# A change to a kernel

A Trainium2 kernel in Tile. Each change is traced through the code before it is run; then its result is given, and at the end why.

## The inputs

From the reference program:

~~~python
kernel_name = 'mk_cond_seq_d2_seqx_r4_a9ae1b'
~~~

The reference program's inputs, by name, type and shape:

~~~text
x: float32 [4, 512, 512]
itok_B_17_1546: int32 [4]
itok_B_1_2: int32 [4]
_lenS: int32 [4]
L0_cond_Wq: float32 [512, 512]
L0_cond_Wk: float32 [512, 512]
L0_cond_Wv: float32 [512, 512]
L0_cond_Wp: float32 [512, 512]
L0_cond_bp: float32 [512]
L0_cond_cW1: float32 [512, 2048]
L0_cond_cb1: float32 [2048]
L0_cond_cW2: float32 [2048, 512]
L0_cond_cb2: float32 [512]
L0_cond_mW1: float32 [1024, 2048]
L0_cond_mb1: float32 [2048]
L0_cond_mW2: float32 [2048, 512]
L0_cond_mb2: float32 [512]
L1_cond_W_down: float32 [3, 512, 256]
L1_cond_b_down: float32 [3, 256]
L1_cond_W_up: float32 [3, 256, 512]
L1_cond_b_up: float32 [3, 512]
L1_cond_ln_w: float32 [3, 512]
L1_cond_ln_b: float32 [3, 512]
~~~

## The kernel

This version passes the check below. Parts that the changes do not touch are left out, as marked.

~~~python
from contextlib import ExitStack
import concourse.bass as bass
import concourse.tile as tile
from concourse import mybir
from concourse.masks import make_identity
from concourse._compat import with_exitstack
F32 = mybir.dt.float32
I32 = mybir.dt.int32
AF = mybir.ActivationFunctionType
ALU = mybir.AluOpType
AX = mybir.AxisListType
PSUM = bass.MemoryType.PSUM
DRAM = bass.MemoryType.DRAM
@with_exitstack
def kernel_body(
    ctx: ExitStack,
    tc: tile.TileContext,
    x: bass.AP,
    codes: bass.AP,
    stream: bass.AP,
    Wq: bass.AP,
    Wk: bass.AP,
    Wv: bass.AP,
    Wp: bass.AP,
    bp: bass.AP,
# ... lines 26 to 40 left out
):
    nc = tc.nc
    B, T, V = x.shape
    HID = cW1.shape[1]
    E, _, BN = W_down.shape
    P = 128
    NT = T // P
    NV = V // P
    NH = HID // P
    NB = BN // P
    HH = HID // 2
    SCALE = float(V) ** -0.5
    EPS = 1e-5
    FIRST_C = (2, 1, 5, 6, 7, 3, 4)
    FIRST = (1, 5, 6, 7, 2, 3, 4)
    SECOND = (3, 1, 5, 6, 7, 2, 4)
    const = ctx.enter_context(tc.tile_pool(name="const", bufs=1))
    small = ctx.enter_context(tc.tile_pool(name="small", bufs=4))
    spill = ctx.enter_context(tc.tile_pool(name="spill", bufs=1, space=DRAM))
    psum = ctx.enter_context(tc.tile_pool(name="psum", bufs=8, space=PSUM))
    def bank(name):
        return psum.tile([P, 512], F32, tag="bank", name=name)
    hidden = [const.tile([P, 8, 512], F32, name=f"hidden{i}") for i in range(4)]
    big = [hidden[i // 2][:, 4 * (i % 2) : 4 * (i % 2) + 4, :] for i in range(8)]
    cms = [const.tile([P, 4, 512], F32, name=f"cms{i}") for i in range(2)]
    mod = [const.tile([P, 4, 512], F32, name=f"mod{i}") for i in range(2)]
    wide = const.tile([P, 8, 512], F32, name="wide")
    slot = [wide[:, 4 * i : 4 * i + 4, :].rearrange("p c n -> p (c n)") for i in range(2)]
    slot += [const.tile([P, 2048], F32, name=f"slot{i}") for i in range(2, 8)]
    wslot = [const.tile([P, 2048], F32, name=f"wslot{i}") for i in range(4)]
    part = const.tile([P, 4, 512], F32, name="part")
    first = const.tile([P, 2, 512], F32, name="first")
    evacs = [0]
    def evacuate(dst, src):
        evacs[0] += 1
        if evacs[0] % 2:
            i = nc.vector.tensor_copy(dst, src)
            if evacs[0] < 20:
                tc.keep_in_program_order(i)
        else:
            nc.scalar.copy(dst, src)
    def weight(engines, src, dst):
        w = dst.rearrange("p (c n) -> p c n", c=4)
        n = 4 // len(engines)
        rows = src.rearrange("(h c p) n -> h p c n", c=n, p=P)
        for i, eng in enumerate(engines):
            eng.dma_start(out=w[:, n * i : n * (i + 1), :], in_=rows[i])
        return w
    def quarters(src, dst, eng):
        w = dst.rearrange("p (c n) -> p c n", c=4)
        for r, k in QUARTERS:
            rows, columns = slice(256 * r, 256 * r + 256), slice(256 * k, 256 * k + 256)
            eng.dma_start(
                out=w[:, 2 * r : 2 * r + 2, columns],
                in_=src[rows, columns].rearrange("(c p) n -> p c n", p=P),
            )
        return w
    QUARTERS = ((0, 0), (0, 1), (1, 0), (1, 1))
    wq = quarters(Wq, slot[0], nc.sync)
    wk = quarters(Wk, slot[1], nc.scalar)
    ident = const.tile([P, P], F32, name="ident")
    make_identity(nc, ident)
    def load_x(b, eng, dst):
        eng.dma_start(out=dst, in_=x[b].rearrange("(t p) v -> p t v", p=P))
        return dst
    def rows_of(t):
        return t.rearrange("p (c n) -> p c n", c=4)
    def load_squares(src, dst, eng):
        squares = src.rearrange("(i r) (d a c) -> a r d i c", r=32, a=4, c=32)
        for a in range(4):
            tc.keep_in_program_order(eng.dma_start(
                out=dst[32 * a : 32 * a + 32].rearrange("p d (i c) -> p d i c", c=32),
                in_=squares[a],
            ))
        return dst
    x_places = (big[0], big[1], rows_of(slot[6]), rows_of(slot[7]))
    x_rows = [load_x(b, nc.sync, x_places[b]) for b in range(2)]
    wp = weight((nc.sync, nc.sync), Wp, slot[3])
    wv = load_squares(Wv, rows_of(slot[2]), nc.sync)
    x_squares = []
    bias_src = (bp, cb1, cb2, mb1, mb2)
    counts = [v.shape[0] // P for v in bias_src]
    nbias = sum(counts)
    bias_rows = const.tile([nbias, P], F32, name="bias_rows")
    at = 0
    for v, n in zip(bias_src, counts):
        nc.gpsimd.dma_start(
            out=bias_rows[at : at + n, :], in_=v.rearrange("(c p) -> c p", p=P)
        )
        at += n
    bias = const.tile([P, nbias], F32, name="bias")
    def load_bias():
        bias_ps = bank("bias_ps")
        nc.tensor.transpose(bias_ps[:, :nbias], bias_rows, ident[:nbias, :nbias])
        nc.vector.tensor_copy(bias, bias_ps[:, :nbias])
    starts = [sum(counts[:i]) for i in range(len(counts))]
    bp_c, cb1_c, cb2_c, mb1_c, mb2_c = (
        bias[:, s : s + n] for s, n in zip(starts, counts)
    )
    pos_i = const.tile([P, NV], I32, name="pos_i")
    nc.gpsimd.iota(pos_i, pattern=[[P, NV]], base=0, channel_multiplier=1)
    code_i = const.tile([P, B], I32, name="code_i")
    nc.gpsimd.dma_start(out=code_i, in_=codes.partition_broadcast(P))
    str_i = const.tile([P, B], I32, name="str_i")
    nc.gpsimd.dma_start(out=str_i, in_=stream.partition_broadcast(P))
    eps = const.tile([P, 1], F32, name="eps")
    nc.vector.memset(eps, EPS)
    touched = const.tile([P, 1], F32, name="touched")
    nc.scalar.copy(touched, eps)
    zeros = const.tile([P, P], F32, name="zeros")
    nc.vector.memset(zeros, 0.0)
    idle_ps = bank("idle_ps")
    for _ in range(8):
        nc.tensor.matmul(idle_ps[:, :P], lhsT=zeros, rhs=zeros, start=True, stop=True)
    def weight_sums(a11, a12, a21, a22, s1, s2, s3, s4, eng=None):
        eng = eng or nc.gpsimd
        eng.tensor_tensor(s1, a21, a22, ALU.add)
        eng.tensor_tensor(s2, s1, a11, ALU.subtract)
        eng.tensor_tensor(s3, a11, a21, ALU.subtract)
        eng.tensor_tensor(s4, a12, s2, ALU.subtract)
    def token_sums(b11, b12, b21, b22, t1, t2, t3, t4, eng=None, pinned=False):
        eng = eng or nc.vector
        for out_, one, two in ((t1, b12, b11), (t2, b22, t1), (t3, b22, b12), (t4, b21, t2)):
            i = eng.tensor_tensor(out_, one, two, ALU.subtract)
            if pinned:
                tc.keep_in_program_order(i)
    def flat(t):
        return t.rearrange("p c n -> p (c n)")
# ... lines 169 to 172 left out
    c1_outer = [spill.tile([P, 3, 2, 2, 256], F32, name=f"c1_outer{u}") for u in range(2)]
    c1_inner = {
        (p, u): spill.tile([P, n], F32, name=f"c1_inner_{p}_{u}")
# ... lines 176 to 178 left out
    def load_c1(u):
        for m in range(2):
            raw = slot[4 + m].rearrange("p (c h n) -> p c h n", c=4, h=2)
            for h in range(2):
                at = h * HH + m * 512 + u * 256
                nc.gpsimd.dma_start(
                    out=raw[:, :, h, :],
                    in_=cW1[:, at : at + 256].rearrange("(c p) n -> p c n", p=P),
                )
    def expand_c1(u, then):
        raw = [t.rearrange("p (c h n) -> p c h n", c=4, h=2) for t in slot[4:6]]
        to = slot[1][:, 1024:].rearrange("p (k n) -> p k n", k=4)
        inner_sums = [to[:, k] for k in range(4)]
        weight_sums(
            raw[0][:, 0, 0, :], raw[0][:, 1, 0, :], raw[1][:, 0, 0, :], raw[1][:, 1, 0, :], *inner_sums
        )
        nc.gpsimd.dma_start(out=c1_inner[1, u], in_=slot[1][:, 1024:])
        yield
        spaces = (slot[1][:, :1024], flat(part)[:, :1024], flat(part)[:, 1024:], flat(first))
        sums = [t.rearrange("p (m c n) -> p m c n", m=2, c=2) for t in spaces]
        for m in range(2):
# ... lines 200 to 206 left out
        nc.gpsimd.dma_start(out=outer[:, 2048:], in_=flat(first))
        yield
        s1 = sums[0]
        weight_sums(s1[:, 0, 0, :], s1[:, 0, 1, :], s1[:, 1, 0, :], s1[:, 1, 1, :], *inner_sums)
        nc.gpsimd.dma_start(out=c1_inner[5, u], in_=slot[1])
        yield
    def c1_plain(p, g, m):
        k, o = C1_PLAIN[p]
        at = o * HH + m * 512 + g * 256
        return cW1[k * 256 : (k + 1) * 256, at : at + 256].rearrange("(c p) n -> p c n", p=P)
    def expand_c1_late(raws, sums):
        units = [(p, u) for p in C1_KEPT for u in range(2)]
        def block_of(i):
            return raws[i % 4].rearrange("p (m c n) -> p m c n", m=2, c=2)
        def load(i):
            p, u = units[i]
            raw = block_of(i)
            if p in C1_SUM:
                nc.gpsimd.dma_start(out=raw, in_=c1_outer[u][:, C1_SUM[p]])
            else:
                for m in range(2):
                    nc.gpsimd.dma_start(out=raw[:, m], in_=c1_plain(p, u, m))
        def begin():
            for i in range(min(4, len(units))):
                load(i)
        def rest():
            for i, (p, u) in enumerate(units):
                raw = block_of(i)
                to = sums[i % 4].rearrange("p (k n) -> p k n", k=4)
                weight_sums(
                    raw[:, 0, 0], raw[:, 0, 1], raw[:, 1, 0], raw[:, 1, 1],
                    *(to[:, k] for k in range(4)),
                )
                if i + 4 < len(units):
                    load(i + 4)
                nc.gpsimd.dma_start(out=c1_inner[p, u], in_=sums[i % 4])
                yield
        return begin, rest()
    PLAIN = {1: (0, 0), 2: (1, 0), 4: (1, 1)}
    def kept(name, units):
        return {
            (p, u): spill.tile([P, 1024 if p in PLAIN else 2048], F32, name=f"{name}_{p}_{u}")
            for p in range(1, 8)
            for u in range(units)
        }
# ... lines 252 to 254 left out
    def block(t):
        return t.rearrange("p (c n) -> p c n", c=4)
    def sums_of(t):
        return t.rearrange("p (k c n) -> p k c n", k=4, c=2)
    def inner_sums(a, to):
        s = sums_of(to)
        weight_sums(
            a[:, 0:2, :P], a[:, 2:4, :P], a[:, 0:2, P:], a[:, 2:4, P:],
            s[:, 0], s[:, 1], s[:, 2], s[:, 3],
        )
# ... lines 265 to 277 left out
    def expand(unit, raw, pairs, last, then):
        src, is_first, dst, u = unit
# ... lines 280 to 285 left out
        def tt(out_, a, b, op):
            nc.gpsimd.tensor_tensor(out_, a, b, op)
        def keep(p, t):
            nc.gpsimd.dma_start(out=dst[p, u], in_=t)
# ... lines 290 to 292 left out
        def plain(*blocks):
            for p, a, t in blocks:
                inner_sums(a, t[:, 1024:])
                keep(p, t[:, 1024:])
                yield
        def fourth(s4, t):
            inner_sums(s4, t[:, 1024:])
            nc.gpsimd.dma_start(out=block(dst[3, u][:, :1024]), in_=s4)
            nc.gpsimd.dma_start(out=dst[3, u][:, 1024:], in_=t[:, 1024:])
            yield
        def full(*sums):
            for p, t in sums:
                inner_sums(block(t[:, :1024]), t[:, 1024:])
                keep(p, t)
                yield
        if last is not None:
            yield from plain((2, a12, one), (1, a11, three), (4, a22, two))
            tt(block(last), a12, s2, ALU.subtract)
            then()
            yield from full((5, one), (7, three), (6, two))
            yield from fourth(block(last), one)
        else:
            yield from plain((2, a12, one))
            tt(a12, a12, s2, ALU.subtract)
            yield from fourth(a12, three)
            yield from plain((1, a11, two), (4, a22, one))
            then()
            yield from full((5, one), (7, three), (6, two))
    def expand_all(units, raw, pairs, last, end=None):
        if last is None:
            load_raw(*units[0][:2], units[0][3], raw)
        for n, unit in enumerate(units):
            def then():
                if n + 1 < len(units):
                    load_raw(*units[n + 1][:2], units[n + 1][3], raw)
                elif end is not None:
                    end()
            yield from expand(unit, raw, pairs, last, then)
    m1_units = [(mW1, True, m1_kept, u) for u in range(4)]
    m2_units = [(mW2, False, m2_kept, u) for u in range(2)]
    def expansion():
        c2_units = [(cW2, False, c2_kept, u) for u in range(2)]
        load_c1(0)
        yield from expand_c1(0, lambda: load_c1(1))
        yield from expand_c1(1, lambda: load_raw(cW2, False, 0, slot[4:6]))
        constants()
        yield from expand_all(
            c2_units + m1_units, slot[4:6], (flat(part), slot[3], slot[1]), flat(first)
        )
    def late_expansion():
        spaces = (flat(mod[0]), flat(mod[1]), slot[0])
        quarters = lambda tiles: [t[:, at : at + 1024] for t in tiles for at in (0, 1024)]
        begin, rest = expand_c1_late(quarters(slot[6:8]), quarters(spaces[:2]))
        yield from expand_all(m2_units, slot[6:8], spaces, None, begin)
        yield from rest
    def inner_weights(src, is_first, store, p, u):
        w = next_weights()
        if p not in PLAIN:
            nc.sync.dma_start(out=w, in_=store[p, u])
        else:
            h, o = PLAIN[p]
            a = block(w[:, :1024])
            if is_first:
                at = o * HH + u * 256
                nc.sync.dma_start(
                    out=a,
                    in_=src[h * V : (h + 1) * V, at : at + 256].rearrange("(c p) n -> p c n", p=P),
                )
            else:
                for i in range(2):
                    at = h * HH + i * HH // 2 + u * 256
                    nc.sync.dma_start(
                        out=a[:, 2 * i : 2 * i + 2, :],
                        in_=src[at : at + 256, o * 256 : o * 256 + 256].rearrange(
                            "(c p) n -> p c n", p=P
                        ),
                    )
            nc.sync.dma_start(out=w[:, 1024:], in_=store[p, u])
        a, s = block(w[:, :1024]), sums_of(w[:, 1024:])
        return {
# ... lines 373 to 375 left out
    def steps(gen, n):
        for _ in range(n):
            next(gen, None)
    expanding = expansion()
    def transposed(get, dst, finish=None):
        begin_transposed(get, dst, finish)()
    def begin_transposed(get, dst, finish=None):
# ... lines 383 to 388 left out
        def end():
            for d in range(4):
                if finish is None:
                    evacuate(dst[:, d, :], ps[d])
                else:
                    finish(d, ps[d])
        return end
    def chunks(t):
        return lambda c: t[:, c, :]
    def into(t):
        return lambda d, ps: evacuate(t[:, d, :], ps)
    w_qk, w_vp = cms
    pos = const.tile([P, NV], F32, name="pos")
    code = const.tile([P, B], F32, name="code")
    ex = const.tile([P, B], F32, name="ex")
    wrap = const.tile([P, B], F32, name="wrap")
    ex_v = const.tile([P, B], F32, name="ex_v")
    ex_bn = const.tile([P, B], F32, name="ex_bn")
    idx_e = const.tile([P, B], I32, name="idx_e")
    idx_d = const.tile([P, B, NV], I32, name="idx_d")
    idx_u = const.tile([P, B, NB], I32, name="idx_u")
    target = const.tile([P, B, NV], F32, name="target")
# ... lines 411 to 426 left out
    def add(dst, a, b):
        nc.vector.tensor_tensor(dst, a, b, ALU.add)
    def block_operands(v0, v1, space, pinned=False):
        t12, t34 = (t.rearrange("p (k c) n -> p k c n", k=2) for t in space)
        b11, b12, b21, b22 = v0[:, 0:2, :], v1[:, 0:2, :], v0[:, 2:4, :], v1[:, 2:4, :]
        t1, t2, t3, t4 = t12[:, 0], t12[:, 1], t34[:, 0], t34[:, 1]
        token_sums(b11, b12, b21, b22, t1, t2, t3, t4, pinned=pinned)
        return {1: b11, 2: b21, 3: b22, 4: t4, 5: t1, 6: t2, 7: t3}
    def minus(out_, one, two):
        nc.vector.tensor_tensor(out_, one, two, ALU.subtract)
    def second_operand(v0, v1, space):
        t12, t34 = (t.rearrange("p (k c) n -> p k c n", k=2) for t in space)
        t1, t2, t3, t4 = t12[:, 0], t12[:, 1], t34[:, 0], t34[:, 1]
        def take(half, at, ps, beside=None):
            c, n = at
            into_ = slice(2 * half + c.start, 2 * half + c.stop)
            nc.scalar.copy(v1[:, into_, n], ps)
            if half == 0:
                minus(t1[:, c, n], ps, v0[:, into_, n])
            else:
                minus(t2[:, c, n], ps, t1[:, c, n])
                minus(t3[:, c, n], ps, v1[:, c, n])
            if beside is not None:
                beside()
            if half == 1:
# ... lines 452 to 457 left out
    temps = [0]
    def seven(rows, matmuls, keep, order, then=None, copy=nc.scalar.copy, at=None):
        w, x, y, c1, c15 = ([None] * rows for _ in range(5))
        def space():
            temps[0] += 1
            k = temps[0] % 4
            return wslot[3][:, 512 * k : 512 * k + 512] if at is None else at[:, k, :]
        for p in order:
            for r in range(rows):
# ... lines 467 to 472 left out
                if p == 1:
                    c1[r] = space()
                    copy(c1[r], ps)
                elif p == 5:
                    c15[r] = space()
# ... lines 478 to 493 left out
    def pair_product(lhs, rhs, out, bias_c=None, beside=None, then=None, at=None):
        def matmuls(p, r, ps, first_):
            for c in range(2):
                nc.tensor.matmul(
                    ps,
                    lhsT=lhs[p][:, c, r * P : (r + 1) * P],
                    rhs=rhs[p][:, c, :],
                    start=(first_ and c == 0),
                    stop=(c == 1),
                    skip_group_check=True,
                )
        def keep(r, place, ps):
            o, k = place
            dst = out[k][:, 2 * o + r, :]
            if bias_c is None:
                nc.scalar.copy(dst, ps)
            else:
                nc.scalar.activation(dst, ps, AF.Identity, bias=bias_c[:, 2 * o + r : 2 * o + r + 1])
            if beside is not None:
                beside(r, place, ps)
        seven(2, matmuls, keep, (1, 2, 5, 6, 7, 4, 3), then, at=at)
    def halves(t):
        return t[:, 0:2, :256], t[:, 2:4, :256], t[:, 0:2, 256:], t[:, 2:4, 256:]
    def left_operand(t, s):
        a11, a12, a21, a22 = halves(t)
        s1, s2, s3, s4 = (s[:, k] for k in range(4))
        return {1: a11, 2: a12, 3: s4, 4: a22, 5: s1, 6: s2, 7: s3}
    def left_sums(t, s):
        with tc.high_priority():
            weight_sums(*halves(t), *(s[:, k] for k in range(4)))
    def right_operand(t, s):
        b11, b21, b12, b22 = halves(t)
        t1, t2, t3, t4 = (s[:, k] for k in range(4))
        return {1: b11, 2: b21, 3: b22, 4: t4, 5: t1, 6: t2, 7: t3}
    def right_from_psum(t, s, copy=True):
        t1, t2, t3, t4 = (s[:, k] for k in range(4))
        def finish(d, ps):
            if copy:
                nc.scalar.copy(t[:, d, :], ps)
            c = d % 2
            if d < 2:
                minus(t1[:, c], ps[:, 256:], t[:, c, :256])
            else:
                minus(t2[:, c], ps[:, 256:], t1[:, c])
                minus(t3[:, c], ps[:, 256:], t[:, c, 256:])
                minus(t4[:, c], ps[:, :256], t2[:, c])
        return finish
    def small_product(
        lhs, rhs, keep, then=None, copy=nc.scalar.copy, order=(1, 5, 6, 2, 7, 3, 4)
    ):
        def matmuls(p, _, ps, first_):
            v = ps.rearrange("p (j n) -> p j n", j=2)
            for j in range(2):
                for c in range(2):
                    nc.tensor.matmul(
                        v[:, j, :],
                        lhsT=lhs[p][:, c, j * P : (j + 1) * P],
                        rhs=rhs[p][:, c, :],
                        start=(first_ and j == 0 and c == 0),
                        stop=(c == 1),
                        skip_group_check=True,
                    )
        seven(
            1, matmuls, lambda _, place, ps: keep(*place, ps.rearrange("p (j n) -> p j n", j=2)),
            order, then, copy,
        )
    def sums_in(t):
        return t.rearrange("p (k c n) -> p k c n", k=4, c=2)
    def right_sums(t, w):
        b11, b21, b12, b22 = halves(t)
        t3, t4, t2, t1 = halves(w)
        for out_, one, two in ((t1, b12, b11), (t2, b22, t1), (t3, b22, b12), (t4, b21, t2)):
            nc.gpsimd.tensor_tensor(out_, one, two, ALU.subtract)
        return {1: b11, 2: b21, 3: b22, 4: t4, 5: t1, 6: t2, 7: t3}
    def folded(lhs, rhs, w, s, then=None, order=(1, 2, 5, 6, 7, 3, 4)):
        s1, s2, s3, s4 = (s[:, k] for k in range(4))
        held = []
        def keep(half, columns, ps):
            if (half, columns) == (0, 0):
                held.append(ps)
                return
            if (half, columns) == (1, 1):
                nc.scalar.copy(w[:, 0:2, :256], held.pop())
            nc.scalar.copy(w[:, 2 * half : 2 * half + 2, 256 * columns : 256 * columns + 256], ps)
            if (half, columns) == (1, 1):
                held.append(ps)
            elif (half, columns) == (0, 1):
                minus(s3, w[:, 0:2, :256], ps)
                minus(s2, held[0], s3)
                add(s1, held[0], w[:, 0:2, 256:])
            elif (half, columns) == (1, 0):
                minus(s4, ps, s2)
        small_product(lhs, rhs, keep, then, order=order)
        return left_operand(w, s)
    xT_kept = [spill.tile([P, 4, 512], F32, name=f"xT_kept{b}") for b in range(B)]
    attn_kept = [spill.tile([P, 4, 512], F32, name=f"attn_kept{b}") for b in range(B)]
    def softmax(k, lhs, rhs, then):
        got = {}
        def keep(half, key_half, ps):
            got[half, key_half] = ps
            if (half, 1 - key_half) not in got:
                return
            blocks = (got[half, 0], got[half, 1])
            tops = small.tile([P, 2, 2], F32, name="tops")
            for i, blk in enumerate(blocks):
                nc.vector.tensor_reduce(tops[:, :, i], blk, AX.X, ALU.max)
            top = small.tile([P, 2], F32, name="top")
            nc.vector.tensor_reduce(top, tops, AX.X, ALU.max)
            low = small.tile([P, 2], F32, name="low")
            nc.scalar.activation(low, top, AF.Copy, scale=-SCALE)
            totals = small.tile([P, 2, 2], F32, name="totals")
            rows = mod[k][:, 2 * half : 2 * half + 2, :]
            for j in range(2):
                for i, blk in enumerate(blocks):
                    nc.scalar.activation(
                        rows[:, j, 256 * i : 256 * i + 256], blk[:, j, :], AF.Exp,
                        bias=low[:, j : j + 1], scale=SCALE, accum_out=totals[:, j, i : i + 1],
                    )
            total = small.tile([P, 2], F32, name="total")
            nc.vector.tensor_reduce(total, totals, AX.X, ALU.add)
            inv = small.tile([P, 2], F32, name="inv")
            nc.vector.reciprocal(inv, total)
            for j in range(2):
                nc.scalar.activation(
                    rows[:, j, :], rows[:, j, :], AF.Copy, scale=inv[:, j : j + 1]
                )
        small_product(lhs, rhs, keep, then, nc.vector.tensor_copy if k else nc.scalar.copy)
    def beside_u(s, u):
        held = {}
        def take(r, place, ps):
            o, k = place
            s1, s2, s3, s4 = (s[k][:, i, r] for i in range(4))
            def lower(ps):
                minus(s2, ps[:, 256:], s3)
                add(s1, ps[:, 256:], u[k][:, r, 256:])
                minus(s4, ps[:, :256], s2)
            if o == 0:
                minus(s3, ps[:, :256], u[k][:, r, 256:])
                if k == 1:
                    lower(held[r])
            elif k == 0:
                lower(ps)
            else:
                held[r] = ps
        return take
    lhs_vp = None
    next_operands = None
    def places(pair):
        return big[2 + 2 * pair : 4 + 2 * pair], (big[6:8], big[0:2])[pair]
    def first_operand(pair):
        xT, t_x = places(pair)
        return begin_transposed(
            chunks(x_rows[2 * pair]), xT[0], right_from_psum(xT[0], sums_in(flat(t_x[0])))
        )
    def both_operands(pair):
        xT, _ = places(pair)
        operands, take = second_operand(*xT, mod)
        beside = right_from_psum(xT[1], sums_in(flat(places(pair)[1][1])), copy=False)
        transposed(
            chunks(x_rows[2 * pair + 1]), xT[1],
# ... lines 654 to 660 left out
    def keep_turned(pair):
        for k in range(2):
            nc.scalar.dma_start(out=xT_kept[2 * pair + k], in_=places(pair)[0][k])
    def turn_squares(k):
        xT, t_x = places(1)
        nc.vector.transpose(xT[k], x_squares[k])
        x_rows.append(load_x(2 + k, nc.sync, x_places[2 + k]))
        b11, b21, b12, b22 = halves(xT[k])
        t = sums_in(flat(t_x[k]))
        token_sums(b11, b12, b21, b22, *(t[:, i] for i in range(4)))
    wq_t, wk_t, s_q, t_k = big[4], big[5], sums_in(wslot[0]), sums_in(wslot[1])
    lhs_q, rhs_k = left_operand(wq_t, s_q), right_operand(wk_t, t_k)
    def turned_quarter(w, r, k):
        ps = bank("tr_ps")
        for j in range(2):
            for i in range(2):
                at = 256 * j + P * i
                nc.tensor.transpose(
                    ps[:, at : at + P], w[:, 2 * r + i, (2 * k + j) * P : (2 * k + j + 1) * P], ident
                )
        return ps.rearrange("p (j n) -> p j n", j=2)
    kept_quarters = []
    def both_quarters(r, k):
        of_q, of_k = turned_quarter(wq, r, k), turned_quarter(wk, r, k)
        place = slice(2 * k, 2 * k + 2), slice(256 * r, 256 * r + 256)
        nc.scalar.copy(wq_t[:, place[0], place[1]], of_q)
        if r == 0:
            nc.vector.tensor_copy(wk_t[:, place[0], place[1]], of_k)
        else:
            nc.scalar.copy(wk_t[:, place[0], place[1]], of_k)
        s1, s2, s3, s4 = (s_q[:, i] for i in range(4))
        t1, t2, t3, t4 = (t_k[:, i] for i in range(4))
# ... lines 693 to 707 left out
    lhs_qk = folded(
        lhs_q, rhs_k, w_qk, sums_in(slot[0]),
        {
            1: [lambda r=r, k=k: both_quarters(r, k) for r, k in QUARTERS[2:]],
            6: [lambda: ends.append(first_operand(0))],
            7: [lambda: ends[0]()],
        },
    )
    load_bias()
    begun = both_operands(0)
    for pair in range(B // 2):
        s0, s1 = 2 * pair, 2 * pair + 1
        xT, t_x = places(pair)
        t_x = [sums_in(flat(t)) for t in t_x]
        u = big[4 - 2 * pair : 6 - 2 * pair]
        attn = big[6:8]
        s_u = [sums_in(wslot[k]) for k in range(2)]
        s_x = [sums_in(wslot[k]) for k in (2, 0)]
        t_p = t_x
        then = {}
        wv_t = mod[0]
        left_sums(x_rows[s0], s_x[0])
        if pair:
            s_x[1] = sums_in(flat(attn[1]))
            left_sums(x_rows[s1], s_x[1])
        if pair == 0:
            with tc.high_priority():
                rhs_wp = right_sums(wp, w_vp)
            steps(expanding, 2)
            s_v = sums_in(slot[2])
            def turn_wv():
                nc.vector.transpose(wv_t, wv)
                weight_sums(*halves(wv_t), *(s_v[:, k] for k in range(4)), nc.vector)
            then[7] = [turn_wv]
        pair_product(lhs_qk, begun, u, beside=beside_u(s_u, u), then=then)
        if pair == 0:
            lhs_vp = folded(
                left_operand(wv_t, s_v), rhs_wp, w_vp, s_v, order=(1, 5, 6, 2, 7, 3, 4)
            )
        steps(expanding, 6 if pair else 4)
        pT, mix = u, xT
        if pair == 0:
            for b in range(2, B):
                nc.scalar.copy(x_places[b][:, 0, :1], u[1][:, 3, :1])
                x_squares.append(load_squares(x[b], x_places[b], nc.sync))
        def turn(k):
            transposed(lambda t: mod[k][:, t, :], pT[k], right_from_psum(pT[k], t_p[k]))
        for k in range(2):
            softmax(
                k, left_operand(u[k], s_u[k]), right_operand(xT[k], t_x[k]),
                {7: [lambda: turn(0)]} if k else None,
            )
            if k == 0 and pair == 0:
                left_sums(x_rows[s1], s_x[1])
        for k in range(2):
            if k == 0:
                def keep(half, tokens, ps):
                    nc.scalar.copy(
                        mix[0][:, 2 * half : 2 * half + 2, 256 * tokens : 256 * tokens + 256], ps
                    )
            else:
                operands, take = second_operand(*mix, mod)
                held = []
                def keep(half, tokens, ps):
                    if (half, tokens) == (1, 1):
                        held.append(ps)
                        return
                    take(half, (slice(0, 2), slice(256 * tokens, 256 * tokens + 256)), ps)
                    if (half, tokens) == (0, 1):
                        take(1, (slice(0, 2), slice(256, 512)), held[0])
            small_product(
                left_operand(x_rows[s0 + k], s_x[k]), right_operand(pT[k], t_p[k]), keep,
                {7: [lambda: turn(1)]} if k == 0 else None,
                nc.scalar.copy if k else nc.vector.tensor_copy,
            )
            if pair == 0:
                turn_squares(k)
            steps(expanding, 6)
        then = {}
        if pair == 0:
            keep_turned(1)
# ... lines 789 to 794 left out
    def next_weights():
        turns[0] += 1
        return wslot[turns[0] % len(wslot)]
    def inner(matmuls, out, width, bias_c=None, tmp=first):
# ... lines 799 to 805 left out
        def product_of(q):
            ps = bank(f"i{q}")
            return matmuls(q, ps)
        def plus(dst, ps, other, o=None):
            if bias_c is None or o is None:
                nc.vector.tensor_tensor(dst, ps, other, ALU.add)
            else:
                nc.vector.scalar_tensor_tensor(
                    dst, ps, bias_c[:, o : o + 1], other, ALU.add, ALU.add
                )
        p1 = product_of(1)
        nc.scalar.copy(c1, p1)
        p5 = product_of(5)
        plus(z21, product_of(6), c1)
# ... lines 820 to 826 left out
    def inner_operands(t, half, sums, eng=None, pinned=False):
        b11, b12 = t[:, :half, :256], t[:, :half, 256:]
        b21, b22 = t[:, half:, :256], t[:, half:, 256:]
        t1, t2, t3, t4 = sums
        token_sums(b11, b12, b21, b22, t1, t2, t3, t4, eng, pinned)
        return {1: b11, 2: b21, 3: b22, 4: t4, 5: t1, 6: t2, 7: t3}
    def gelu(block, half, bias_c, tiles):
        for t in tiles:
            nc.scalar.activation(
                block[:, t, :], block[:, t, :], AF.Gelu,
                bias=bias_c[:, 8 * half + t : 8 * half + t + 1],
            )
    def combine_first(p, h, tiles, z, bias_c):
# ... lines 840 to 854 left out
        elif p == 4:
            add(h21, z, h21)
            gelu(h[2], 1, bias_c, span)
    in_rows = [t.rearrange("p (c n) -> p c n", c=4) for t in slot]
    def load_attn(pair, slots=(0, 1)):
        for k, i in enumerate(slots):
            nc.sync.dma_start(out=in_rows[i], in_=attn_kept[2 * pair + k])
    def c1_operands(slots=(0, 1, 2, 3)):
        at0, at1, t12, t34 = (in_rows[i] for i in slots)
# ... lines 864 to 866 left out
        def inner_sums(p, k, eng=None):
            s = mod[1][:, 2 * k : 2 * k + 2, :].rearrange("p a (b n) -> p (a b) n", b=2)
            t = operands[p]
            s1, s2, s3, s4 = (s[:, i : i + 1, :] for i in range(4))
            if eng is None:
                return inner_operands(t, 1, [s1, s2, s3, s4], pinned=True)
            c11, c12, c21, c22 = t[:, :1, :256], t[:, :1, 256:], t[:, 1:, :256], t[:, 1:, 256:]
            eng.tensor_tensor(s1, c12, c11, ALU.subtract)
            eng.tensor_tensor(s2, c22, s1, ALU.subtract)
            eng.tensor_tensor(s3, c22, c12, ALU.subtract)
            eng.tensor_tensor(s4, c21, s2, ALU.subtract)
            return {1: c11, 2: c21, 3: c22, 4: s4, 5: s1, 6: s2, 7: s3}
        def minus(out_, one, two):
            tc.keep_in_program_order(nc.vector.tensor_tensor(out_, one, two, ALU.subtract))
        minus(t1, b12, b11)
        def rest():
            minus(t2, b22, t1)
            yield
            minus(t3, b22, b12)
            minus(t4, b21, t2)
            yield
        return operands, inner_sums, rest()
    def fetch(out, in_):
        tc.keep_in_program_order(nc.sync.dma_start(out=out, in_=in_))
    def c1_two_level(p, h, rhs, after, beside):
        a = []
        for g in range(2):
# ... lines 894 to 896 left out
            else:
# ... lines 898 to 908 left out
                if p not in C1_BESIDE:
                    fetch(out=w[:, 1024:], in_=c1_inner[p, g])
            a.append(w.rearrange("p (k n) -> p k n", k=8))
        if p in C1_BESIDE:
            for out_, one, two, op in (
# ... lines 914 to 919 left out
        def halves_of(ps):
            return ps.rearrange("p (j n) -> p j n", j=2)
        def matmuls(q, g, ps, first_):
            for j in range(2):
                nc.tensor.matmul(
                    halves_of(ps)[:, j, :],
                    lhsT=a[g][:, at_[q], j * P : (j + 1) * P],
                    rhs=rhs[q][:, 0, :],
                    start=(first_ and j == 0),
                    stop=True,
                    skip_group_check=True,
                )
        def keep(g, place, ps):
            o, t = place
            first_tile, tokens = 4 * o + 2 * g, slice(256 * t, 256 * t + 256)
            tiles = slice(first_tile, first_tile + 2)
            h11, h12, h21, h22 = (b[:, tiles, tokens] for b in h)
            z = halves_of(ps)
            if p == 2:
                nc.scalar.copy(h11, z)
            elif p == 1:
                nc.scalar.copy(h21, z)
                add(h11, z, h11)
            elif p == 5:
                nc.scalar.copy(h22, z)
            elif p in (3, 4):
                dst = {3: h12, 4: h21}[p]
                add(dst, z, dst)
                if place in ((0, 1), (1, 0)):
                    i, half = {3: (1, 0), 4: (2, 1)}[p]
                    gelu(h[i], half, cb1_c, (first_tile, first_tile + 1))
            else:
                add(h21, z, h21)
                nc.gpsimd.tensor_tensor({6: h12, 7: h22}[p], h22, h21, ALU.add)
            if p == 7 and place in ((0, 1), (1, 0)):
                gelu(h[3], 1, cb1_c, (first_tile, first_tile + 1))
        then = {6: [beside], 7: [beside], 4: [beside]} if beside is not None and p != 2 else {}
        if p == 4:
            then[2] = [lambda: after(p, 0)]
        copy = nc.vector.tensor_copy if p in (3, 4) else nc.scalar.copy
        seven(2, matmuls, keep, (1, 5, 6, 2, 7, 3, 4), then, copy, at=mod[0])
        if p == 5:
            gelu(h[0], 0, cb1_c, range(8))
# ... lines 963 to 966 left out
    def c1_layer(h, rhs, after, more, beside):
# ... lines 968 to 970 left out
        def prepare(i):
            if i < len(two):
                ready[two[i]] = inner_sums(two[i], i % 2, nc.gpsimd if more else None)
        prepare(0)
        for p in FIRST_C:
            if p in two:
# ... lines 977 to 979 left out
                if more:
                    next(rest, None)
                yield
                continue
            for g in range(2):
# ... lines 985 to 1001 left out
                for t in range(4):
# ... lines 1003 to 1008 left out
                    if p == 2:
                        nc.scalar.copy(h[0][:, 4 * g + t, :], ps)
                    else:
                        combine_first_tile(p, h, 4 * g + t, ps, cb1_c)
                if p == 2:
                    next(rest, None)
                after(p, g)
                if more:
                    beside()
                yield
    def combine_first_tile(p, h, t, ps, bias_c):
        h11, h12, h21, h22 = (b[:, t, :] for b in h)
        if p == 6:
            add(ps, ps, h21)
            add(h12, ps, h22)
            nc.scalar.copy(h21, ps)
        elif p == 7:
            add(ps, ps, h21)
            add(h22, ps, h22)
            nc.scalar.copy(h21, ps)
            gelu(h[3], 1, bias_c, (t,))
        else:
# ... lines 1031 to 1034 left out
    def m1_operands():
        at0, at1, t1, t2 = in_rows[:4]
        def operand(p):
            if p == 5:
                nc.vector.tensor_tensor(t1, at1, at0, ALU.subtract)
            elif p == 6:
                nc.vector.tensor_tensor(t2, cms[1], t1, ALU.subtract)
            elif p == 7:
                nc.vector.tensor_tensor(at1, cms[1], at1, ALU.subtract)
            elif p == 4:
                nc.vector.tensor_tensor(t1, cms[0], t2, ALU.subtract)
            return {1: at0, 5: t1, 6: t2, 7: at1, 2: cms[0], 3: cms[1], 4: t1}[p]
        def operands(i):
            sums = slot[4 + i % 2].rearrange("p (k c n) -> p k c n", k=4, c=2)
            return inner_operands(operand(FIRST[i]), 2, [sums[:, k] for k in range(4)])
        return operands
    def m1_layer(h, operands, rhs, after):
        for i, p in enumerate(FIRST):
# ... lines 1053 to 1055 left out
            for g in range(2):
                a = []
                for j in range(2):
                    a.append(inner_weights(mW1, True, m1_kept, p, 2 * g + j))
                def matmuls(q, ps):
                    out_ps = ps.rearrange("p (j n) -> p j n", j=2)
                    for j in range(2):
                        for c in range(2):
                            nc.tensor.matmul(
                                out_ps[:, j, :],
                                lhsT=a[j][q][:, c, :],
                                rhs=now[q][:, c, :],
                                start=(c == 0),
                                stop=(c == 1),
                            )
                    return out_ps
# ... lines 1072 to 1077 left out
                after(p, g)
                yield
    def outer(out_, one, two, tiles):
        i = nc.vector.tensor_tensor(out_[:, tiles, :], one[:, tiles, :], two[:, tiles, :], ALU.subtract)
        tc.keep_in_program_order(i)
    LOW, HIGH = slice(0, 4), slice(4, 8)
# ... lines 1084 to 1086 left out
        def operands(i, eng=None):
            s = [
                slot[(6, 4)[i % 2] + k].rearrange("p (k c n) -> p k c n", k=2, c=4)
                for k in range(2)
            ]
            t = {1: h11, 3: h22, 5: t1, 7: t3, 6: t2, 2: h21, 4: t4}[SECOND[i]]
            return inner_operands(t, 4, [s[k // 2][:, k % 2] for k in range(4)], eng, pinned=True)
        def differences(kind, tiles):
            out_, one, two = {
                1: (t1, h12, h11), 2: (t2, h22, t1), 3: (t3, h22, h12), 4: (t4, h21, t2)
            }[kind]
            outer(out_, one, two, tiles)
# ... lines 1099 to 1116 left out
        def begin():
            if not busy:
                differences(3, LOW)
# ... lines 1120 to 1122 left out
        operands, differences, _, ready, begin = made
# ... lines 1124 to 1144 left out
            def matmuls(q, ps):
                for k in range(4):
                    nc.tensor.matmul(
                        ps[:, :256],
                        lhsT=a[k // 2][q][:, k % 2, :],
                        rhs=now[q][:, k, :],
                        start=(k == 0),
                        stop=(k == 3),
                    )
                return ps[:, :256]
# ... lines 1155 to 1171 left out
    def blocks_of(pair_tiles):
        return [pair_tiles[s][:, 2 * o : 2 * o + 2, :] for o, s in ((0, 0), (0, 1), (1, 0), (1, 1))]
    PLACE = {6: (0, 1), 7: (1, 1), 2: (0, 0), 4: (1, 0)}
    def c_last(pair):
        def last(p, c, z):
            if p == 5:
                return
            o, s = PLACE[p]
            one, two = {6: (c[1], c[3]), 7: (c[2], c[3]), 2: (c[0], z), 4: (c[2], z)}[p]
            for d in range(2):
                nc.vector.scalar_tensor_tensor(
                    cms[s][:, 2 * o + d, :], one[:, d, :],
                    target[:, 2 * pair + s, 2 * o + d : 2 * o + d + 1], two[:, d, :],
                    ALU.add, ALU.add,
                )
        return last
    def m_last(p, c, z):
        def y(o, s):
            return cms[s][:, 2 * o : 2 * o + 2, :]
        if p == 5:
            for at, t in (((0, 0), c[0]), ((0, 1), c[3]), ((1, 1), c[3])):
                add(y(*at), y(*at), t)
            return
        done = y(*PLACE[p])
        add(done, done, {6: c[1], 7: c[2]}.get(p, z))
        nc.vector.tensor_scalar(done, done, 0.0, 1.0, ALU.max, ALU.min)
        if p == 7:
            add(y(1, 0), y(1, 0), c[2])
# ... lines 1200 to 1202 left out
    def gathered(dst, rows, idx):
        nc.gpsimd.indirect_dma_start(
            out=dst,
            out_offset=None,
            in_=rows,
            in_offset=bass.IndirectOffsetOnAxis(ap=idx, axis=0),
        )
    bu_rows = b_up.rearrange("e (k o) -> (e k) o", o=1)
    def load_adapter(b, w, aff):
# ... lines 1212 to 1214 left out
        bd = small.tile([P, NB], F32, name="bd")
        bu = small.tile([P, NV], F32, name="bu")
# ... lines 1217 to 1227 left out
    def with_bias(y, bu, y1):
        for c in range(NV):
            nc.scalar.activation(y1[:, c, :], y[:, c, :], AF.Identity, bias=bu[:, c : c + 1])
    def down(y, wd, bd, g, n, tokens=slice(0, 512)):
        ps = bank("down_ps")[:, : tokens.stop - tokens.start]
        for c in range(NV):
            nc.tensor.matmul(
                ps,
                lhsT=wd[:, c, n * P : (n + 1) * P],
                rhs=y[:, c, tokens],
                start=(c == 0),
                stop=(c == NV - 1),
            )
        nc.scalar.activation(g[:, n, tokens], ps, AF.Gelu, bias=bd[:, n : n + 1])
# ... lines 1242 to 1259 left out
    def pinned(i):
        tc.keep_in_program_order(i)
    def root(mv, pin=None):
        rstd = small.tile([P, 1], F32, name="rstd")
        i = nc.scalar.activation(rstd, mv[:, 1:2], AF.Sqrt, bias=eps)
        if pin is not None:
            pin(i)
        return rstd
    def shifted(b, h, rstd, aff, t, eng):
        nc.scalar.activation(h, h, AF.Copy, scale=rstd)
        nc.gpsimd.tensor_tensor(h, h, aff[:, 1, :], ALU.add)
        eng.dma_start(out=out[b, t * P : (t + 1) * P, :], in_=h)
    def normalised(b, h, ps, aff, t, eng):
        stats = small.tile([P, 6], F32, name="stats")
        nc.vector.bn_stats(stats, ps)
        mv = small.tile([P, 2], F32, name="mv")
# ... lines 1276 to 1284 left out
    def adapter(b, y, loaded, g, rows, y1, eng):
        wd, wu, bd, bu, aff = loaded
        for n in range(NB):
            down(y, wd, bd, g, n)
            yield
        with_bias(y, bu, y1)
        yield
        for t in range(NT):
            normalised(b, rows[:, t, :], up_product(g, wu, y1, t), aff, t, eng)
            yield
    def last_adapter(b, y, loaded, g, rows, y1, eng):
# ... lines 1296 to 1300 left out
        def scaled(t, pieces, mv):
            for columns, ps in pieces:
                pinned(nc.vector.scalar_tensor_tensor(
                    rows[:, t, columns], ps, mv[:, 0:1], aff[:, 0, columns],
                    ALU.subtract, ALU.mult,
                ))
            rstd = root(mv, pinned)
            pinned(nc.vector.reciprocal(rstd, rstd))
            return rstd
        def finish(t, columns, rstd, eng):
            h = rows[:, t, columns]
            pinned(nc.vector.scalar_tensor_tensor(
                h, h, rstd, aff[:, 1, columns], ALU.mult, ALU.add
            ))
            eng.dma_start(out=out[b, t * P : (t + 1) * P, columns], in_=h)
        before = lambda: None
        for t in range(NT):
            stats = small.tile([P, 2, 6], F32, name="stats")
            mv = small.tile([P, 2], F32, name="mv")
# ... lines 1320 to 1337 left out
                def before(t=t, h=h):
                    pinned(nc.vector.tensor_tensor(h, h, aff[:, 1, :], ALU.add))
                    eng.dma_start(out=out[b, t * P : (t + 1) * P, :], in_=h)
# ... lines 1341 to 1346 left out
    def next_hidden():
        h11, h12, h21, h22 = turned
        turned[:] = [h22, h11, h21, h12]
        return list(turned)
# ... lines 1351 to 1353 left out
    for pair in range(B // 2):
# ... lines 1355 to 1358 left out
        for _ in c1_layer(h, c1_rhs, made[2], final, lambda: steps(extra, 1)):
            if not final:
                steps(between, 2)
        for _ in between:
# ... lines 1363 to 1365 left out
        def beside_c2(i, pair=pair):
            if i == 4:
                load_attn(pair)
            elif i == 6:
                m1_rhs.append(m1_made(0))
        for _ in second_layer(made, cW2, c2_kept, blocks_of(cms), c_last(pair), None, beside_c2):
# ... lines 1372 to 1375 left out
        def with_input(s, pair=pair):
            tc.keep_in_program_order(nc.gpsimd.dma_start(out=in_rows[3], in_=xT_kept[2 * pair + s]))
            for d in range(4):
                tc.keep_in_program_order(
                    nc.gpsimd.tensor_tensor(
                        cms[s][:, d, :], cms[s][:, d, :], in_rows[3][:, d, :], ALU.add
                    )
                )
        for i, _ in enumerate(m1_layer(h, m1_made, m1_rhs[0], made[2])):
# ... lines 1385 to 1388 left out
        for _ in between:
# ... lines 1390 to 1396 left out
        def load(s, first_slot, pair=pair, loads=loads):
            loads[s] = load_adapter(2 * pair + s, slot[first_slot], slot[first_slot + 1])
        def adapt(s, space, eng, pair=pair, loads=loads, kind=adapter):
            return kind(2 * pair + s, cms[s], loads[s], *space, eng)
        def adapters(adapt=adapt):
            for s in (1, 0):
                yield from adapt(s, (first, part, cms[s]), nc.gpsimd)
        next_rhs = []
        def beside_m2(i, pair=pair, final=final, load=load):
            if final:
                if i == 3:
                    load(1, 2)
                elif i == 4:
                    load(0, 0)
            elif i == 5:
                load_attn(pair + 1)
            elif i == 6:
                next_rhs.append(c1_operands())
                load(1, 4)
        one = None
        for i, _ in enumerate(
            second_layer(made, mW2, m2_kept, blocks_of(mod), m_last, mb2_c, beside_m2)
        ):
# ... lines 1420 to 1431 left out
_INS = [
# ... lines 1433 to 1455 left out
def kernel(**inputs):
# ... lines 1457 to 1461 left out
    for name in _INS:
        a = np.ascontiguousarray(inputs[name])
        arrays[f"in_{name}"] = a
        args.append(
            nc.dram_tensor(
# ... lines 1467 to 1469 left out
    out = nc.dram_tensor("out_0", tuple(inputs["x"].shape), F32, kind="ExternalOutput").ap()
# ... lines 1471 to 1475 left out
~~~

## The check

Each version is built for the chip and then run in the instruction-level simulator with its race detector on. The run must end, and the outputs must be finite and agree with the reference within bounds. A version can fail by a data race, a semaphore race, a deadlock, NaN or inf, wrong values, a read of memory that it has not written, or a refusal by the build. The simulator fills memory that was never written with NaN and refuses most reads of bytes that still belong to an earlier tile. Tile gives a tile its slot at its first write; tiles of one tag take their slots in the order in which the code first writes them, while other ready work may be reordered; a deadlock over slots is found when the kernel is built. The race detector takes semaphore waits and drains, with what follows from them, as order. Queue order serves between TensorE's matmuls and transposes, except in the row-tile case below; on another engine it does not order a compute instruction's write after an earlier compute instruction's read, whatever the distance. It also counts as data races, when nothing orders them, two engines on one PSUM bank and 32-partition quadrant, reads included; two matmuls from different row tiles of one tiling mode into one bank and quadrant; and two Pool instructions in which different Q7 cores both read or both write the same 16 partitions, the cores being counted from each operand's start partition. A wait on an engine's compute instruction covers its earlier compute instructions. Most reads of SBUF or PSUM bytes last written under another tensor's name are refused, padding included.

## Change 1, to the kernel above

~~~diff
--- before.py
+++ after.py
@@ -112,12 +112,18 @@
                 out=dst[32 * a : 32 * a + 32].rearrange("p d (i c) -> p d i c", c=32),
                 in_=squares[a],
             ))
-        return dst
+            yield
     x_places = (big[0], big[1], rows_of(slot[6]), rows_of(slot[7]))
     x_rows = [load_x(b, nc.sync, x_places[b]) for b in range(2)]
     wp = weight((nc.sync, nc.sync), Wp, slot[3])
-    wv = load_squares(Wv, rows_of(slot[2]), nc.sync)
-    x_squares = []
+    wv = rows_of(slot[2])
+    for _ in load_squares(Wv, wv, nc.sync):
+        pass
+    x_squares = x_places[2:4]
+    def later_squares():
+        for b in range(2, B):
+            yield from load_squares(x[b], x_places[b], nc.scalar)
+    squares_later = later_squares()
     bias_src = (bp, cb1, cb2, mb1, mb2)
     counts = [v.shape[0] // P for v in bias_src]
     nbias = sum(counts)
@@ -575,6 +581,8 @@
             if (half, columns) == (1, 1):
                 nc.scalar.copy(w[:, 0:2, :256], held.pop())
             nc.scalar.copy(w[:, 2 * half : 2 * half + 2, 256 * columns : 256 * columns + 256], ps)
+            if w is w_vp:
+                next(squares_later, None)
             if (half, columns) == (1, 1):
                 held.append(ps)
             elif (half, columns) == (0, 1):
@@ -609,6 +617,7 @@
                         rows[:, j, 256 * i : 256 * i + 256], blk[:, j, :], AF.Exp,
                         bias=low[:, j : j + 1], scale=SCALE, accum_out=totals[:, j, i : i + 1],
                     )
+            next(squares_later, None)
             total = small.tile([P, 2], F32, name="total")
             nc.vector.tensor_reduce(total, totals, AX.X, ALU.add)
             inv = small.tile([P, 2], F32, name="inv")
@@ -746,10 +755,6 @@
             )
         steps(expanding, 6 if pair else 4)
         pT, mix = u, xT
-        if pair == 0:
-            for b in range(2, B):
-                nc.scalar.copy(x_places[b][:, 0, :1], u[1][:, 3, :1])
-                x_squares.append(load_squares(x[b], x_places[b], nc.sync))
         def turn(k):
             transposed(lambda t: mod[k][:, t, :], pT[k], right_from_psum(pT[k], t_p[k]))
         for k in range(2):
~~~

### Trace

1. The hunks, in order.
 - `load_squares` loses `return dst` and gains a `yield` in its loop, one after each of its four `dma_start` calls. It is now a generator.
 - `wv` becomes the view `rows_of(slot[2])`, and a `for` drains `load_squares(Wv, wv, nc.sync)`.
 - `x_squares` becomes `x_places[2:4]`, the views of `slot[6]` and `slot[7]`. `squares_later` chains two `load_squares` generators, for b = 2 and b = 3, on `nc.scalar`.
 - `folded`'s `keep` gains `next(squares_later, None)` under `if w is w_vp`.
 - `softmax`'s `keep` gains `next(squares_later, None)` after the Exp loops.
 - The block under `if pair == 0` is removed: two one-column `nc.scalar.copy` writes into `x_places[b]` and both complete square loads on `nc.sync`.

2. The load of Wv. Is every DMA still issued? The `for` takes four yields, a = 0, 1, 2, 3, covering `dst[0:32]`, `[32:64]`, `[64:96]` and `[96:128]`. The fifth advance ends the generator. All 128 partitions of `slot[2]` are requested before `nc.vector.transpose(wv_t, wv)`, and `wv` names the same view. This closes.

3. Names. `w_qk, w_vp = cms` is bound before either `folded` call, so the closure finds it. The first call passes `w_qk`, which is `cms[0]`, so `w is w_vp` is false. The second passes the very object `w_vp`, so it is true. `B` and `x_places` are bound before `later_squares` runs. Nothing here raises an error.

4. Legality of the moved DMAs. The destination is SBUF, `dst[32 * a : 32 * a + 32]`, with partitions in dim 0; the split into `i c` stays inside a partition. The source is DRAM, F32 to F32, with no cast and no transpose flag. The Trainium skill, on "DMA: Bandwidth & Descriptors", places plain copies on SP or ACT, so `nc.scalar` is permitted. Only the order of issue on the ACT queue changes.

5. How many units does `squares_later` hold? Two batches, b = 2 and 3, with four DMAs each, give eight. One `next` issues exactly one: the first runs to the DMA a = 0 of b = 2 and stops at `yield`; the fourth issues a = 3 of b = 2; the fifth resumes, ends b = 2 and issues a = 0 of b = 3; the eighth issues a = 3 of b = 3. Eight advances are therefore needed before both batches are requested.

6. Advances in `folded` for `w_vp`. `keep` is called by `small_product` for the places (0,0), (0,1), (1,0) and (1,1). The body of `seven` is partly left out, but `held`, `got[half, key_half]` and the four output blocks show one call for each place.
 - (0,0): `held.append(ps)` then `return`, before the new line. No advance.
 - (1,1): `held.pop()` is copied, then the block, then one advance.
 - (0,1): one advance.
 - (1,0): one advance.
 The total is 3: b = 2 with a = 0, 1, 2.

7. Advances in `softmax` during pair 0. Its `keep` returns when `(half, 1 - key_half) not in got`. Of four places, two calls return early and two go on, one for each half. Each of those two advances once. The loop `for k in range(2): softmax(...)` gives 2 × 2 = 4. The fourth advance overall issues a = 3 of b = 2; the fifth, sixth and seventh issue a = 0, 1, 2 of b = 3. The total before the second `for k` loop is 3 + 4 = 7, not 8.

8. Could another place supply the eighth before use? The diff adds only those two advancing lines, and unchanged left-out lines cannot name the new `squares_later`. The pair 0 `small_product` calls that follow use their own `keep`, which only copies or calls `take`. No advance occurs there.

9. The reads. `turn_squares(0)` runs `nc.vector.transpose(xT[0], x_squares[0])` on `slot[6]`; all four squares of b = 2 have been requested, and Tile orders the read after them. This closes. It then issues `load_x(2, ...)` into `slot[6]`, a write after that read, which Tile's dependency tracking also orders.

10. `turn_squares(1)` reads `x_squares[1]`, all 128 partitions of `slot[7]`. The DMAs issued for it cover 0-31, 32-63 and 64-95. Who writes partitions 96-127? The removed block did, with a complete `load_squares(x[3], ...)`; now the fourth DMA is not in the program yet. Other printed users of `slot[7]` are `late_expansion` and the second-layer `operands`, both later; the printed part of `expansion` works in `slot[4:6]`, `slot[3]` and `slot[1]`. The body of `constants` is left out and is not judged. No printed line writes those 32 partitions first. A semaphore cannot help, since Tile's tracking adds a wait only for an access already in program order.

11. The eighth advance comes in pair 1, in the first `softmax` `keep` to complete. It writes square-layout data into partitions 96-127 of `slot[7]`, after `load_x(3, ...)` put `x_rows[3]` there. `small_product(left_operand(x_rows[s0 + k], s_x[k]), ...)` for k = 1 reads `x_rows[3]` afterwards. `left_sums` was formed earlier from the row layout, so operands would be inconsistent. That is a second fault, of values, met later.

12. The removed one-column copies. They made the square loads follow the write of `u[1]`. They supplied no data that remains needed, as the DMAs overwrite those columns. Losing them takes away that wait on the write of `u[1]`; `slot[6]` and `slot[7]` have no printed earlier reader in conflict. No race follows.

13. Weighing. The missing eighth load is certain on every schedule, because it is a count made while the program is built. It is first met at the VectorE transpose in `turn_squares(1)`, which would take 32 never-written partitions of `slot[7]`, filled with NaN by the simulator. The overwritten `x_rows[3]` comes only in pair 1. The forecast is a failure by a read of memory that was never written; the same fact could be reported as NaN.

Verdict before the run: it reads memory that it has not written, or goes out of bounds (chance of passing: 4 in 100).

### Result

The version read memory that it had not written, or went out of bounds.

~~~text
RuntimeError: Attempt to read data for sbuf tensor slot7_80 (id: 20) accessed memory that's partially uninitialized
~~~

## Trying a fix

Steps 7 and 10 found this fault: seven advances against eight pieces. The message's `slot7_80` is `slot[7]`, whose partitions 96-127 lack their load when `turn_squares(1)` transposes it; "partially uninitialized" fits that. Draining `squares_later` at the reader guarantees the missing piece.

~~~diff
--- before.py
+++ after.py
@@ -673,4 +673,6 @@
     def turn_squares(k):
         xT, t_x = places(1)
+        for _ in squares_later:
+            pass
         nc.vector.transpose(xT[k], x_squares[k])
         x_rows.append(load_x(2 + k, nc.sync, x_places[2 + k]))
~~~

The drain in `turn_squares(0)` issues the eighth DMA, before either `load_x` into `slot[7]`, so the transpose has all 128 partitions. The generator is then empty, and the pair 1 advances do nothing, which also closes step 11. Spread loads on ACT remain. No new tile or space is needed. The remaining risk is a left-out user of `slot[6]` or `slot[7]`, or a pinned-order conflict, hidden by the first fault. Chance of passing: 85 in 100.

The patched version passed the check.

The run confirms that draining `squares_later` before the transpose leaves no unwritten read. It would pass with any shortfall, so it does not prove the count of seven; nor was the patched version run on a chip. The patch cures the fault, but the last square comes in program order only after the pair 0 `small_product` call for `k == 0` in the second `for k` loop. The forecast's "either `load_x` into `slot[7]`" is false: only `load_x(3, ...)` writes there; `load_x(2, ...)` writes `slot[6]`.

## Why change 1 failed

The deciding rule comes from the code's count and the message: bytes must be written before they are read, and Tile's tracking makes a read wait for a write only if that write is already in the program. Before the change, `load_squares` was a plain function that issued all four DMAs of a batch at once, so the transpose had a load for each partition. A chip would be harmed as well (not run), since the code gives the transpose no input data for a quarter of batch 3's partitions, and it would take whatever `slot[7]` held.

The trace in hindsight. The forecast was right, and by the real cause. Steps 5 to 7 decided it, with step 10. Step 4 is false in its last sentence: the square loads of batches 2 and 3 also move from `nc.sync` to `nc.scalar`, so more than the order of issue on the ACT queue changes; the fault does not depend on this. Step 6 rested on one `keep` call per place, since `seven` is partly left out. The failure fits that count, but the repair cannot test it, because its drain takes however many pieces remain. The effect of `constants` was left open in step 10; the result shows that nothing filled the gap. The second fault of step 11, a late square overwriting `x_rows[3]` in pair 1, was not reached in the run; the patched version does not have it, because `turn_squares(0)` empties the generator in pair 0.

To carry over. When loads issued in one go become a generator advanced from callbacks, count, for each reader, the advances made before it in program order, leaving out each call that returns before its `next`, and compare that count with the number of pieces up to the last one that the reader needs.
